# A change to a kernel

A Trainium2 kernel in raw Bass. Each change is traced through the code before it is run; then its result is given, and at the end why.

## The inputs

From the reference program:

~~~python
kernel_name = 'mk_decoder_preln_d1_seqx_r4_05b178'
~~~

The reference program's inputs, by name, type and shape:

~~~text
x: float32 [8, 256, 512]
ctx_2048: float32 [8, 256, 512]
L0_attn_q_w: float32 [512, 512]
L0_attn_k_w: float32 [512, 512]
L0_attn_v_w: float32 [512, 512]
L0_attn_g_w: float32 [512, 512]
L0_attn_out_w: float32 [512, 512]
L0_attn_fc1_w: float32 [512, 2048]
L0_attn_fc1_b: float32 [2048]
L0_attn_fc2_w: float32 [2048, 512]
L0_attn_fc2_b: float32 [512]
L0_attn_retn_norm_w: float32 [512]
L0_attn_final_norm_w: float32 [512]
L0_xattn_time_decay: float32 [512]
L0_xattn_time_first: float32 [512]
L0_ffn_gate_w: float32 [16, 512]
L0_ffn_expert_bias: float32 [16]
L0_ffn_w_gate: float32 [16, 256, 512]
L0_ffn_w_up: float32 [16, 256, 512]
L0_ffn_w_down: float32 [16, 512, 256]
L0_ffn_sw_gate: float32 [256, 512]
L0_ffn_sw_up: float32 [256, 512]
L0_ffn_sw_down: float32 [512, 256]
~~~

## The kernel

This version passes the check below. Parts that the changes do not touch are left out, as marked.

~~~python
from contextlib import ExitStack
import numpy as np
import concourse.bass as bass
from concourse import mybir
F32 = mybir.dt.float32
F32R = mybir.dt.float32r
ALU = mybir.AluOpType
ACT = mybir.ActivationFunctionType
AX_X = mybir.AxisListType.X
P = 128
B, S, D = 8, 256, 512
NT = B * S // P
ST = S // P
KC = D // P
H = 16
DH = D // H
HG = P // DH
HALF = H // 2
# ... lines 19 to 22 left out
IC = I // P
TB = 512
NB = B * S // TB
BT = TB // P
EPS = 1e-5
NEG = -1e38
PASSES = ((0, 0), (0, 1), (1, 0))
def bcast(ap, shape):
    return ap.to_broadcast(shape)
def attention_phase(nc, a, acc, ident):
    with ExitStack() as ctx:
        def sb(name, shape, dt=F32):
            return ctx.enter_context(nc.sbuf_tensor(name + "_sb", shape, dt))
        def sem(name):
            return ctx.enter_context(nc.semaphore(name))
# ... lines 38 to 44 stand in the diff
        sin = sb("sin_t", [P, ST, DH])
        rnw = sb("retn_w", [P, KC])
        xin = sb("xin", [P, ST, D])
        h = sb("h_rows", [P, ST, D])
        hT = sb("hT_halves", [P, 2, ST, KC, P], F32R)
# ... lines 50 to 74 stand in the diff
        half_set = sem("a_half_set")
        x_loaded = sem("a_x_loaded")
        bn_made = sem("a_bn_made")
        bn_passed = sem("a_bn_passed")
        stats_made = sem("a_stats_made")
        ln_step = sem("a_ln_step")
        h_made = sem("a_h_made")
        hT_up = sem("a_hT_up")
        hT_hi = sem("a_hT_hi")
        hT_lo = sem("a_hT_lo")
        proj_up = sem("a_proj_up")
# ... lines 86 to 89 left out
        qkT_up = sem("a_qkT_up")
        qkT_copied = sem("a_qkT_copied")
        scores_up = sem("a_scores_up")
        scores_masked = sem("a_scores_masked")
        o_up = sem("a_o_up")
        o_copied = sem("a_o_copied")
        o_squared = sem("a_o_squared")
        nv = sem("a_norm_dve")
        ng = sem("a_norm_pool")
        on_gated = sem("a_on_gated")
        oT_up = sem("a_oT_up")
        oT_hi = sem("a_oT_hi")
# ... lines 102 to 139 stand in the diff
                    var = mv[:, :, 1]
                    ve, rstd, t, s = (lnc[:, k, :] for k in range(4))
                    n = LN * b
                    pool.wait_ge(stats_made, ST * (b + 1))
                    if not (isinstance(b, int) and b == 0):
                        pool.wait_ge(h_made, b)
                    pool.tensor_tensor(ve, var, eps[:, 0:ST], ALU.add).then_inc(ln_step, 1)
                    pool.wait_ge(ln_step, n + 1)
                    pool.tensor_tensor(rstd, ve, mhalf[:, 0:ST], ALU.pow).then_inc(ln_step, 1)
                    pool.wait_ge(ln_step, n + 2)
                    pool.tensor_tensor(t, rstd, rstd, ALU.mult).then_inc(ln_step, 1)
                    pool.wait_ge(ln_step, n + 3)
                    pool.tensor_tensor(ve, t, var, ALU.mult).then_inc(ln_step, 1)
                    pool.wait_ge(ln_step, n + 4)
                    pool.tensor_tensor(t, ve, eps[:, 0:ST], ALU.add).then_inc(ln_step, 1)
                    pool.wait_ge(ln_step, n + 5)
                    pool.tensor_tensor(ve, t, mhalf[:, 0:ST], ALU.pow).then_inc(ln_step, 1)
                    pool.wait_ge(ln_step, n + 6)
                    pool.tensor_tensor(s, rstd, ve, ALU.mult).then_inc(ln_step, 1)
# ... lines 159 to 183 stand in the diff
                    if more:
                        ln_scales(b + 1)
                        rotate(b + 1, 0, 0)
                        rotate(b + 1, 0, 1)
                    norm(b)
                    if more:
                        rotate(b + 1, 1, 0)
                        rotate(b + 1, 1, 1)
                ln_scales(0)
                for st in range(ST):
                    rotate(0, st, 0)
                    rotate(0, st, 1)
                turn(0, True)
                with pool.Fori(1, B - 1) as b:
                    turn(b, True)
# ... lines 199 to 229 stand in the diff
                        act.wait_ge(o_up, 2 * b + half + 1)
                        act.wait_ge(on_gated, b)
                        act.activation(o[:, :, half * HALF:(half + 1) * HALF, :],
                                       yps[:, :, 0:HALF * (DH + 1)].rearrange("p s (h d) -> p s h d", h=HALF),
                                       ACT.Copy).then_inc(o_copied, 1)
                    act.wait_ge(o_copied, 2 * b + 2)
                    act.wait_ge(oT_up, ST * b)
                    act.activation(on[:, :, :].rearrange("p s (h d) -> p (s h) d", h=H),
# ... lines 238 to 254 stand in the diff
                turn(B - 1, False)
            @block.vector
            def _(dve):
                def ln_stats(b):
                    dve.wait_ge(x_loaded, 16 * (b + 1))
                    for st in range(ST):
                        dve.bn_stats(st6[:, st, :], xin[:, st, :]).then_inc(bn_made, 1)
                    dve.wait_ge(bn_made, ST * b + ST).then_inc(bn_passed, 1)
                    for st in range(ST):
                        dve.bn_aggr(mv[:, st, :], st6[:, st, :]).then_inc(stats_made, 1)
                def ln_rows(b):
                    dve.wait_ge(ln_step, LN * (b + 1))
                    dve.wait_ge(hT_up, ST * b)
                    for st in range(ST):
                        dve.tensor_scalar(acc[:, bass.ds(ST * b + st, 1), :].rearrange("p a d -> p (a d)"),
                                          xin[:, st, :], mv[:, st, 0:1], lnc[:, 1, st:st + 1],
                                          ALU.subtract, ALU.mult)
                        last = dve.tensor_scalar(h[:, st, :], xin[:, st, :], mv[:, st, 0:1],
                                                 lnc[:, 3, st:st + 1], ALU.subtract, ALU.mult)
                    last.then_inc(h_made, 1)
                def hT_rest(b, st):
                    dve.wait_ge(hT_hi, ST * b + st + 1)
                    dve.tensor_tensor(hT[:, 1, st, :, :], xps[:, st, :].rearrange("p (k t) -> p k t", k=KC),
                                      hT[:, 0, st, :, :].bitcast(F32), ALU.subtract).then_inc(hT_lo, 1)
                def rotate(b, st, w):
                    n = 2 * ST * b + 2 * st + w
                    dve.wait_ge(proj_up, 4 * (ST * b + st) + w + 1)
                    if not (isinstance(n, int) and n == 0):
                        dve.wait_ge(qk_rotated, n)
                    src = pps[:, w, :].rearrange("p (h d) -> p h d", h=H)
                    dve.tensor_tensor(tcos[:, :].rearrange("p (h d) -> p h d", h=H), src,
                                      bcast(cos[:, st:st + 1, :], [P, H, DH]), ALU.mult)
                    pair = pps[:, w, :].rearrange("p (h d t) -> p h d t", h=H, t=2)
                    swap = tsin[:, :].rearrange("p (h d t) -> p h d t", h=H, t=2)
                    sign = sin[:, st:st + 1, :].rearrange("p s (d t) -> p s d t", t=2)
                    for t in range(2):
                        last = dve.tensor_tensor(swap[:, :, :, t], pair[:, :, :, 1 - t],
                                                 bcast(sign[:, :, :, t], [P, H, DH // 2]), ALU.mult)
                    last.then_inc(rot_read, 1)
                def masks(b, half):
                    for j in range(HALF):
                        hh = half * HALF + j
                        dve.wait_ge(scores_up, H * b + hh + 1)
                        if j == 0:
                            dve.wait_ge(o_up, 2 * b + half)
                        x = hh % 2
                        dve.tensor_tensor(scm[:, j, 0:2 * P], xps[:, x, 0:2 * P],
                                          mask[:, hh, :, :].rearrange("p a t -> p (a t)"), ALU.mult)
# ... lines 303 to 312 stand in the diff
                                             op0=ALU.mult, op1=ALU.max).then_inc(nv, 1)
                    dve.wait_ge(nv, n + 2)
                    dve.tensor_scalar(t, t, 1.0, None, ALU.max).then_inc(nv, 1)
                    dve.wait_ge(nv, n + 3)
                    dve.reciprocal(den, t).then_inc(nv, 1)
                    dve.wait_ge(nv, n + 4)
                    dve.tensor_tensor(aa, den, invn[:, :, :], ALU.mult).then_inc(nv, 1)
                    dve.wait_ge(o_squared, b + 1)
# ... lines 321 to 328 stand in the diff
                                            [P, ST * H, DH]), ALU.mult).then_inc(nv, 1)
                def out_rows(b):
                    for st in range(ST):
                        dve.wait_ge(oT_hi, ST * b + st + 1)
                        dve.tensor_tensor(oT[:, 1, st, :, :], xps[:, st, :].rearrange("p (k t) -> p k t", k=KC),
                                          oT[:, 0, st, :, :].bitcast(F32), ALU.subtract).then_inc(oT_lo, 1)
                    for st in range(ST):
                        row = acc[:, bass.ds(ST * b + st, 1), :].rearrange("p a d -> p (a d)")
                        dve.wait_ge(out_up, ST * b + st + 1)
                        dve.wait_ge(h_made, b + 1)
                        dve.tensor_tensor(row, yps[:, st, :], row, ALU.add).then_inc(r_added, 1)
                def turn(b, more):
                    if more:
                        ln_stats(b + 1)
                    masks(b, 0)
                    if more:
                        ln_rows(b + 1)
                        hT_rest(b + 1, 0)
                        rotate(b + 1, 0, 0)
                    masks(b, 1)
                    if more:
                        rotate(b + 1, 0, 1)
# ... lines 351 to 376 stand in the diff
                turn(B - 1, False)
            @block.tensor
            def _(pe):
                def hT_turn(b, st):
                    pe.wait_ge(h_made, b + 1)
                    if st == 0 and not isinstance(b, int):
                        pe.wait_ge(scores_masked, H * (b - 1) + HALF - 1)
                    elif not isinstance(b, int):
                        pe.wait_ge(scores_masked, H * (b - 1) + H - 1)
                    for k in range(KC):
                        last = pe.transpose(xps[:, st, k * P:(k + 1) * P], h[:, st, k * P:(k + 1) * P],
                                            ident[:, :])
                    last.then_inc(hT_up, 1)
                def project(b, st, w):
                    if w == 0:
                        pe.wait_ge(hT_lo, ST * b + st + 1)
                    if w < 2:
                        n = 2 * ST * b + 2 * st + w
                        if not (isinstance(n, int) and n < 2):
# ... lines 396 to 398 left out
                    for n, (i, j) in enumerate(PASSES):
                        for k in range(KC):
                            last = pe.matmul(pps[:, w, :], hT[:, i, st, k, :], whl[:, j, w, k, :],
                                             start=(n == 0 and k == 0), stop=(n == 2 and k == KC - 1))
                    last.then_inc(proj_up, 1)
                def qkT_turn(b, u):
                    w, st = u // ST, u % ST
                    pe.wait_ge(qk_rotated, 2 * ST * b + 2 * st + w + 1)
                    if u >= 2:
                        pe.wait_ge(qkT_copied, 2 * ST * b + u - 1)
                    for k in range(KC):
                        last = pe.transpose(xps[:, u % 2, k * P:(k + 1) * P], qk[:, w, st, k * P:(k + 1) * P],
                                            ident[:, :])
                    last.then_inc(qkT_up, 1)
                def scores(b, half):
                    for hh in range(half * HALF, (half + 1) * HALF):
                        if hh < 2:
# ... lines 416 to 426 stand in the diff
                    pe.wait_ge(v_copied, ST * b + ST)
                    if half == 0:
                        pe.wait_ge(r_added, ST * b)
                    else:
                        pe.wait_ge(o_copied, 2 * b + 1)
                    n = DH + 1
                    for j in range(HALF):
                        hh = half * HALF + j
                        pe.matmul(yps[:, 0, j * n:(j + 1) * n], scm[:, j, 0:P], v[:, 0, hh, :],
                                  start=True, stop=True)
                        pe.matmul(yps[:, 1, j * n:(j + 1) * n], scm[:, j, P:2 * P], v[:, 0, hh, :],
                                  start=True, stop=False)
                        last = pe.matmul(yps[:, 1, j * n:(j + 1) * n], scm[:, j, 2 * P:3 * P], v[:, 1, hh, :],
                                         start=False, stop=True)
                    last.then_inc(o_up, 1)
                def out_proj(b):
                    pe.wait_ge(on_gated, b + 1)
                    for st in range(ST):
                        if st == 0:
                            pe.wait_ge(scores_masked, H * b + H)
                        for k in range(KC):
                            last = pe.transpose(xps[:, st, k * P:(k + 1) * P], on[:, st, k * P:(k + 1) * P],
                                                ident[:, :])
                        last.then_inc(oT_up, 1)
                    pe.wait_ge(o_copied, 2 * b + 2)
                    for st in range(ST):
                        pe.wait_ge(oT_lo, ST * b + st + 1)
                        for n, (i, j) in enumerate(PASSES):
                            for k in range(KC):
                                last = pe.matmul(yps[:, st, :], oT[:, i, st, k, :], whl[:, j, 4, k, :],
                                                 start=(n == 0 and k == 0), stop=(n == 2 and k == KC - 1))
                        last.then_inc(out_up, 1)
                def turn(b, more):
# ... lines 460 to 462 left out
                    if more:
# ... lines 464 to 467 left out
                    if more:
                        project(b + 1, 0, 1)
                    values(b, 1)
                    if more:
                        project(b + 1, 0, 2)
                        project(b + 1, 0, 3)
                        hT_turn(b + 1, 1)
# ... lines 475 to 486 stand in the diff
                turn(B - 1, False)
def columns_phase(nc, weight, acc, ident, cols):
    with ExitStack() as ctx:
        def sb(name, shape, dt=F32):
            return ctx.enter_context(nc.sbuf_tensor(name + "_sb", shape, dt))
        def sem(name):
            return ctx.enter_context(nc.semaphore(name))
        sq = sb("c_squares", [P, D])
        ms = sb("c_sums", [P, 2])
        sc = sb("c_scales", [P, 3, 2])
        consts = sb("c_consts", [P, 3])
        h = sb("c_rows", [P, 2, D])
        w = sb("c_weight", [P, D])
        xps = ctx.enter_context(nc.psum_tensor("c_ps", [P, 2, 512], F32))
        const_set = sem("c_const_set")
        w_loaded = sem("c_w_loaded")
# ... lines 503 to 513 left out
        with nc.Block() as block:
            @block.sync
            def _(sp):
                sp.dma_start(w[:, :], weight.partition_broadcast(P)).then_inc(w_loaded, 16)
            @block.gpsimd
            def _(pool):
# ... lines 520 to 522 left out
                def scale(t, par):
                    s = [sc[:, k, par:par + 1] for k in range(3)]
                    pool.wait_ge(squared, t + 1)
                    pool.tensor_tensor(s[0], ms[:, par:par + 1], consts[:, 0:1], ALU.mult).then_inc(sc_step, 1)
                    pool.wait_ge(sc_step, 3 * t + 1)
                    pool.tensor_tensor(s[1], s[0], consts[:, 1:2], ALU.add).then_inc(sc_step, 1)
                    pool.wait_ge(sc_step, 3 * t + 2)
                    pool.tensor_tensor(s[2], s[1], consts[:, 2:3], ALU.pow).then_inc(sc_step, 1)
# ... lines 531 to 537 left out
            def _(act):
# ... lines 539 to 541 left out
                def hi(t, par):
                    act.wait_ge(h_up, t + 1).then_inc(act_passed, 1)
                    act.activation(place(0, t), xps[:, par, :].rearrange("p (k t) -> p k t", k=KC),
                                   ACT.Copy).then_inc(hi_made, 1)
# ... lines 546 to 557 left out
            def _(dve):
                def turn(t, par, first=False):
# ... lines 560 to 562 left out
                    dve.scalar_tensor_tensor(out=h[:, par, :], in0=rows(t), scalar=sc[:, 2, par:par + 1],
                                             in1=w[:, :], op0=ALU.mult, op1=ALU.mult).then_inc(h_made, 1)
                def lo(t, par):
                    dve.wait_ge(hi_made, t + 1)
                    dve.tensor_tensor(place(1, t), xps[:, par, :].rearrange("p (k t) -> p k t", k=KC),
                                      place(0, t).bitcast(F32), ALU.subtract).then_inc(lo_made, 1)
                dve.wait_ge(w_loaded, 16)
# ... lines 570 to 592 left out
def expert_phase(nc, tag, count, gated, w_dram, acc, cols, cw=None, norm_w=None, bias=None, out=None):
    NU = 2 if gated else 1
    W1 = NU * KC * I
    WC = W1 + IC * D
    Q = WC // NB
    func = ACT.Silu if gated else ACT.Gelu_apprx_tanh
    with ExitStack() as ctx:
        def sb(name, shape, dt=F32):
            return ctx.enter_context(nc.sbuf_tensor(f"{tag}_{name}_sb", shape, dt))
        def sem(name):
            return ctx.enter_context(nc.semaphore(f"{tag}_{name}"))
        raw = sb("w_raw", [P, WC])
        whl = sb("w_halves", [P, 2, 2, WC], F32R)
        sil = sb("silu", [P, IC, TB])
        hid = sb("hidden", [P, IC, TB])
        hh = sb("hidden_halves", [P, 2, 2, IC, TB], F32R)
# ... lines 609 to 612 left out
        const_loaded = sem("const_loaded")
        w_loaded = sem("w_loaded")
        w_scaled = sem("w_scaled")
        w_hi = sem("w_hi")
        w_lo = sem("w_lo")
# ... lines 618 to 634 left out
        with nc.Block() as block:
            @block.sync
            def _(sp):
                if nw is not None:
                    sp.dma_start(nw[:, :], norm_w).then_inc(const_loaded, 16)
                    sp.wait_ge(const_loaded, 16)
                    sp.dma_start(b1[:, :], bias).then_inc(const_loaded, 16)
                sp.dma_start(raw[:, :], w_dram[0]).then_inc(w_loaded, 16)
                with sp.Fori(1, count) as e:
                    sp.wait_ge(w_lo, SPLIT * e)
                    sp.dma_start(raw[:, :], w_dram[e]).then_inc(w_loaded, 16)
# ... lines 646 to 652 left out
            def _(pool):
                def w_rest(e, par, q):
                    at = slice(q * Q, (q + 1) * Q)
                    pool.wait_ge(w_hi, SPLIT * e + q + 1)
                    pool.tensor_tensor(whl[:, par, 1, at], raw[:, at], whl[:, par, 0, at].bitcast(F32),
                                       ALU.subtract).then_inc(w_lo, 1)
                def w_scale(e):
                    pool.wait_ge(w_loaded, 16 * (e + 1))
                    w = raw[:, 0:W1].rearrange("p (k n) -> p k n", k=KC)
                    pool.tensor_tensor(w, w, bcast(nw[:, :].rearrange("p (k o) -> p k o", o=1), [P, KC, I]),
                                       ALU.mult).then_inc(w_scaled, 1)
                def hidden_rest(n, par):
                    for c in range(IC):
                        pool.wait_ge(hid_hi, IC * n + c + 1)
                        pool.tensor_tensor(hh[:, par, 1, c, :], hid[:, c, :], hh[:, par, 0, c, :].bitcast(F32),
                                           ALU.subtract).then_inc(hid_lo, 1)
# ... lines 669 to 675 left out
                if nw is not None:
                    pool.wait_ge(const_loaded, 32)
# ... lines 678 to 686 left out
            def _(act):
                def w_first(e, par, q):
                    at = slice(q * Q, (q + 1) * Q)
                    if q == 0:
                        act.wait_ge(w_loaded, 16 * (e + 1))
                        if nw is not None:
                            act.wait_ge(w_scaled, e + 1)
                    act.activation(whl[:, par, 0, at], raw[:, at], ACT.Copy).then_inc(w_hi, 1)
                def hidden(e, j, par, first=False):
                    n = NB * e + j
                    for c in range(IC):
# ... lines 698 to 702 left out
                        else:
                            act.wait_ge(const_loaded, 32).then_inc(act_passed, 1)
                            act.activation(hid[:, c, :], gps[:, c, 0, :], func,
                                           bias=b1[:, bass.ds(IC * e + c, 1)]).then_inc(hid_made, 1)
                    for c in range(IC):
# ... lines 708 to 710 left out
                        act.activation(hh[:, j % 2, 0, c, :], hid[:, c, :], ACT.Copy).then_inc(hid_hi, 1)
# ... lines 712 to 728 left out
            def _(dve):
# ... lines 730 to 736 left out
                def add(e, j):
                    n = NB * e + j
                    for t in range(BT):
                        dve.wait_ge(down_up, BT * n + t + 1)
                        row = acc[:, BT * j + t, :]
                        if cw is None:
                            dve.tensor_tensor(row, dps[:, t, :], row, ALU.add).then_inc(added, 1)
                        else:
                            weight = cw[:, bass.ds(e, 1), BT * j + t:BT * j + t + 1]
                            dve.scalar_tensor_tensor(out=row, in0=dps[:, t, :],
                                                     scalar=weight.rearrange("p a b -> p (a b)"), in1=row,
                                                     op0=ALU.mult, op1=ALU.add).then_inc(added, 1)
# ... lines 749 to 761 left out
            def _(pe):
                def first(e, j, par):
                    n = NB * e + j
                    if j == 0:
                        pe.wait_ge(w_lo, SPLIT * (e + 1))
# ... lines 767 to 798 left out
                if nw is not None:
                    pe.wait_ge(const_loaded, 32)
# ... lines 801 to 808 left out
def ffn_wkv_phase(nc, a, acc, ident, cols, cw):
# ... lines 810 to 816 left out
    with ExitStack() as ctx:
        def sb(name, shape, dt=F32):
            return ctx.enter_context(nc.sbuf_tensor(f"k_{name}_sb", shape, dt))
        def sem(name):
            return ctx.enter_context(nc.semaphore(f"k_{name}"))
# ... lines 822 to 826 left out
        hh = sb("hidden_halves", [P, 2, 2, IC, TB], F32R)
# ... lines 828 to 831 left out
        kT = sb("kT", [P, KC, S])
        vT = sb("vT", [P, KC, S])
        pp = sb("pp", [P, KC, S + 1])
        av = sb("aa", [P, KC, S + 1])
# ... lines 836 to 866 left out
        xps = ctx.enter_context(nc.psum_tensor("k_x_ps", [P, ST, 512], F32))
        const_loaded = sem("const_loaded")
# ... lines 869 to 928 left out
        with nc.Block() as block:
            @block.sync
            def _(sp):
                def load_w(n, e1_, e2_):
                    if e1_ is not None:
                        sp.wait_ge(w1_lo, n + 2)
                        sp.dma_start(raw1[:, :], a["ffn_w"][e1_, :, 0:W1]).then_inc(w1_loaded, 16)
                    if e2_ is not None:
                        sp.wait_ge(w2_lo, n + 1)
                        sp.dma_start(raw2[:, :], a["ffn_w"][e2_, :, W1:W1 + W2]).then_inc(w2_loaded, 16)
# ... lines 939 to 959 left out
                for n, (dst, src) in enumerate(loads):
                    sp.dma_start(dst, src).then_inc(const_loaded, 16)
                    sp.wait_ge(const_loaded, 16 * (n + 1))
# ... lines 963 to 990 left out
            def _(pool):
# ... lines 992 to 996 left out
                def w1_rest(n, par):
                    pool.wait_ge(w1_hi, n + 1)
                    pool.tensor_tensor(w1h[:, par, 1, :], raw1[:, :], w1h[:, par, 0, :].bitcast(F32),
                                       ALU.subtract).then_inc(w1_lo, 1)
                def w2_rest(n, par):
                    pool.wait_ge(w2_hi, n + 1)
                    pool.tensor_tensor(w2h[:, par, 1, :], raw2[:, :], w2h[:, par, 0, :].bitcast(F32),
                                       ALU.subtract).then_inc(w2_lo, 1)
                def hidden_rest(n, par):
                    for c in range(IC):
                        pool.wait_ge(hid_hi, IC * n + c + 1)
                        pool.tensor_tensor(hh[:, par, 1, c, :], hid[:, c, :], hh[:, par, 0, c, :].bitcast(F32),
                                           ALU.subtract).then_inc(hid_lo, 1)
                def scales(b, ln, stats, step):
                    pool.wait_ge(stats, 2 * ST * (b + 1))
                    pool.tensor_tensor(rstd[:, ln, 0, :], mv[:, ln, :, 1], consts[:, 0, :], ALU.add).then_inc(step, 1)
                    pool.wait_ge(step, 2 * b + 1)
                    pool.tensor_tensor(rstd[:, ln, 1, :], rstd[:, ln, 0, :], consts[:, 1, :], ALU.pow).then_inc(step, 1)
                def differences(b):
                    pool.wait_ge(pp_made, b + 1)
                    pool.tensor_tensor(e2b[:, :, :], kT[:, :, :], pp[:, :, 1:S + 1], ALU.subtract).then_inc(d2_made, 1)
                def differences_out(b):
                    pool.wait_ge(d4_made, b + 1)
                    pool.tensor_tensor(e1[:, :, :], pp[:, :, 0:S], e1[:, :, :], ALU.subtract).then_inc(d3_made, 1)
                def values(b):
                    pool.wait_ge(v_loaded, 16 * (b + 1))
                    pool.wait_ge(exps, 4 * b + 4)
                    pool.tensor_tensor(kT[:, :, :], e2b[:, :, :], vT[:, :, :], ALU.mult).then_inc(bv_made, 1)
                def values_out(b):
                    if not (known(b) and b == 0):
                        pool.wait_ge(cols_lo, ST * b)
                        pool.wait_ge(logits_up, b)
                    pool.tensor_tensor(t1[:, :, :], e2[:, :, :], vT[:, :, :], ALU.mult).then_inc(n2_made, 1)
                def denominator(b):
                    pool.wait_ge(bb_made, b + 1)
                    pool.wait_ge(aa_made, b + 1)
                    pool.tensor_tensor(e1b[:, :, :], e1[:, :, :], bv[:, :, 0:S], ALU.mult).then_inc(d_made, 1)
                    pool.wait_ge(d_made, 2 * b + 1)
                    pool.tensor_tensor(e1b[:, :, :], e1b[:, :, :], e2[:, :, :], ALU.add).then_inc(d_made, 1)
# ... lines 1036 to 1081 left out
            def _(act):
                def w1_first(n, par):
# ... lines 1084 to 1086 left out
                    act.activation(w1h[:, par, 0, :], raw1[:, :], ACT.Copy).then_inc(w1_hi, 1)
                def w2_first(n, par):
# ... lines 1089 to 1091 left out
                    act.activation(w2h[:, par, 0, :], raw2[:, :], ACT.Copy).then_inc(w2_hi, 1)
                def hidden(n, s, hb):
                    for c in range(IC):
# ... lines 1095 to 1097 left out
                        act.wait_ge(const_loaded, 96).then_inc(act_passed, 1)
                        act.activation(hid[:, c, :], gps[:, c, :], ACT.Gelu_apprx_tanh,
                                       bias=b1[:, bass.ds(IC * QS * hb + IC * s + c, 1)]).then_inc(hid_made, 1)
                    for c in range(IC):
# ... lines 1102 to 1104 left out
                        act.activation(hh[:, s % 2, 0, c, :], hid[:, c, :], ACT.Copy).then_inc(hid_hi, 1)
# ... lines 1106 to 1113 left out
                def x_columns(b):
                    act.wait_ge(y_made, b + 1)
                    for st in range(ST):
                        act.wait_ge(cols_up, ST * b + st + 1)
                        act.activation(xT[:, st, :, :], xps[:, st, :].rearrange("p (k t) -> p k t", k=KC),
                                       ACT.Copy).then_inc(xT_copied, 1)
                def logit_exps(b):
                    act.wait_ge(logits_up, b + 1)
                    act.activation(score[:, :, :], xps[:, 0, 0:ST * NE].rearrange("p (s e) -> p s e", s=ST),
                                   ACT.Exp, scale=-1.0).then_inc(logits_exp, 1)
# ... lines 1124 to 1144 left out
                act.wait_ge(const_loaded, 96)
                act.activation(dexp[:, :], decay[:, :], ACT.Exp).then_inc(decay_exp, 1)
                act.activation(b2h[:, 0, :], b2[:, :], ACT.Copy).then_inc(b2_hi, 1)
                act.wait_ge(const_set, 8)
                act.activation(oneh[:, :], one[:, :], ACT.Copy).then_inc(b2_hi, 1)
# ... lines 1150 to 1171 left out
            def _(dve):
# ... lines 1173 to 1178 left out
                def ln_rows(b, ln, step, made):
                    dve.wait_ge(step, 2 * b + 2)
                    for st in range(ST):
                        dve.tensor_scalar(kr[ln][:, st, :], rows(b, st), mv[:, ln, st, 0:1],
                                          rstd[:, ln, 1, st:st + 1], ALU.subtract, ALU.mult).then_inc(made, 1)
                def x1(b):
                    dve.wait_ge(x_loaded, 16 * (b + 1))
                    for st in range(ST):
                        dve.tensor_tensor(rows(b, st), rows(b, st), xin[:, st, :], ALU.add).then_inc(x_added, 1)
                    dve.wait_ge(x_added, ST * b + ST).then_inc(passed, 1)
                    stats(b, 0, ln1_stats)
                def y_rows(b):
                    for st in range(ST):
                        dve.wait_ge(y_up, ST * b + st + 1)
                        dve.tensor_tensor(rows(b, st), xps[:, st, :], rows(b, st), ALU.add).then_inc(y_added, 1)
# ... lines 1194 to 1230 left out
                def quotient(b):
                    dve.wait_ge(aa_made, b + 1)
                    dve.wait_ge(d_made, 2 * b + 1)
                    dve.tensor_tensor(e1[:, :, :], e1[:, :, :], av[:, :, 0:S], ALU.mult).then_inc(y_step, 1)
                    dve.wait_ge(n2_made, b + 1)
                    dve.wait_ge(y_step, 3 * b + 1)
                    dve.tensor_tensor(e1[:, :, :], e1[:, :, :], t1[:, :, :], ALU.add).then_inc(y_step, 1)
# ... lines 1238 to 1240 left out
                    dve.tensor_tensor(e1[:, :, :], e1[:, :, :], e1b[:, :, :], ALU.mult).then_inc(y_made, 1)
                def turned_halves(b):
                    for st in range(ST):
                        dve.wait_ge(xT_copied, ST * b + st + 1)
                        dve.tensor_scalar(place(0, b, st), xT[:, st, :, :], 1.0, None, ALU.mult).then_inc(cols_hi, 1)
                    for st in range(ST):
                        dve.wait_ge(cols_hi, ST * b + st + 1)
                        dve.tensor_tensor(place(1, b, st), xT[:, st, :, :], place(0, b, st).bitcast(F32),
                                          ALU.subtract).then_inc(cols_lo, 1)
                def routed(b):
                    n = RS * b
                    dve.wait_ge(logits_exp, b + 1)
                    dve.tensor_scalar(score[:, :, :], score[:, :, :], 1.0, None, ALU.add).then_inc(route, 1)
# ... lines 1254 to 1280 left out
                def add(n, j):
                    if not (known(n) and n < 1):
                        dve.wait_ge(added, BT * n)
                    for t in range(BT):
                        dve.wait_ge(down_up, BT * n + t + 1)
                        row = acc[:, bass.ds(BT * j + t, 1), :].rearrange("p a d -> p (a d)")
                        dve.tensor_tensor(row, dps[:, t, :], row, ALU.add).then_inc(added, 1)
# ... lines 1288 to 1315 left out
                dve.wait_ge(const_loaded, 96)
                dve.wait_ge(const_set, 8)
                dve.tensor_scalar(dexp[:, :], dexp[:, :], -1.0, None, ALU.mult).then_inc(passed, 1)
# ... lines 1319 to 1442 left out
def build(nc, a, out, stop=9):
    with ExitStack() as ctx:
        acc = ctx.enter_context(nc.sbuf_tensor("acc", [P, NT, D], F32))
        ident = ctx.enter_context(nc.sbuf_tensor("identity", [P, P], F32))
# ... lines 1447 to 1512 left out
~~~

## The check

Each version is built for the chip and then run in the instruction-level simulator with its race detector on. The run must end, and the outputs must be finite and agree with the reference within bounds. A version can fail by a data race, a semaphore race, a deadlock, NaN or inf, wrong values, a read of memory that it has not written, or a refusal by the build. The simulator fills memory that was never written with NaN and refuses most reads of bytes that still belong to an earlier tile. The race detector takes semaphore waits and drains, with what follows from them, as order. Queue order serves between TensorE's matmuls and transposes, except in the row-tile case below; on another engine it does not order a compute instruction's write after an earlier compute instruction's read, whatever the distance. It also counts as data races, when nothing orders them, two engines on one PSUM bank and 32-partition quadrant, reads included; two matmuls from different row tiles of one tiling mode into one bank and quadrant; and two Pool instructions in which different Q7 cores both read or both write the same 16 partitions, the cores being counted from each operand's start partition. A wait on an engine's compute instruction covers its earlier compute instructions. Most reads of SBUF or PSUM bytes last written under another tensor's name are refused, padding included.

## Change 1, to the kernel above

~~~diff
--- before.py
+++ after.py
@@ -38,7 +38,6 @@
         NW = 5
         whl = sb("attn_w_halves", [P, 2, NW, KC, D], F32R)
         scm = sb("scores_masked_sb", [P, HALF, 3 * P])
-        wraw = scm[:, :, :].rearrange("p h n -> p (h n)")[:, 0:KC * D].rearrange("p (k n) -> p k n", k=KC)
         mask = sb("decay_mask", [P, H, 2, P])
         invn = sb("inv_mask_norm", [P, ST, H])
         cos = sb("cos_t", [P, ST, DH])
@@ -50,25 +49,31 @@
         tcos = sb("rot_cos", [P, D])
         tsin = sb("rot_sin", [P, D])
         qk = sb("qk_rows", [P, 2, ST, D])
-        qkT = sb("qk_cols", [P, 2, KC, S])
+        qT = sb("q_cols", [P, KC, S])
+        kT = sb("k_cols", [P, HG, KC, S])
+        wraw = [scm[:, :, :].rearrange("p h n -> p (h n)")[:, 0:KC * D].rearrange("p (k n) -> p k n", k=KC),
+                qk[:, :, :, :].rearrange("p w s d -> p (w s) d")]
         v = sb("v_and_ones", [P, ST, H, DH + 1])
         gate = sb("gate_rows", [P, ST, D])
         o = sb("o_and_denom", [P, ST, H, DH + 1])
         on = sb("o_normed", [P, ST, D])
-        oT = sb("oT_halves", [P, 2, ST, KC, P], F32R)
+        oT = hT
         st6 = sb("bn6", [P, ST, 6])
         mv = sb("mean_var", [P, ST, 2])
         lnc = sb("ln_consts", [P, 4, ST])
         mhalf = sb("minus_half", [P, ST * H])
         eps = sb("eps_t", [P, ST * H])
-        inv_dh = sb("inv_dh", [P, ST * H])
         sm = sb("norm_small", [P, 6, ST, H])
         xps = ctx.enter_context(nc.psum_tensor("x_ps", [P, 2, 512], F32))
         yps = ctx.enter_context(nc.psum_tensor("y_ps", [P, 2, 512], F32))
         pps = ctx.enter_context(nc.psum_tensor("proj_ps", [P, 4, 512], F32))
-        const_loaded = sem("a_const_loaded")
-        w_loaded = sem("a_w_loaded")
-        w_scaled = sem("a_w_scaled")
+        rnw_loaded = sem("a_rnw_loaded")
+        ident_loaded = sem("a_ident_loaded")
+        rot_loaded = [sem("a_cos_loaded"), sem("a_sin_loaded")]
+        invn_loaded = sem("a_invn_loaded")
+        mask_loaded = sem("a_mask_loaded")
+        w_loaded = [sem("a_w_even_loaded"), sem("a_w_odd_loaded")]
+        zeros_set = sem("a_zeros_set")
         w_hi = sem("a_w_hi")
         w_lo = sem("a_w_lo")
         ones_set = sem("a_ones_set")
@@ -102,38 +107,35 @@
         oT_lo = sem("a_oT_lo")
         out_up = sem("a_out_up")
         r_added = sem("a_r_added")
-        NV, NG, LN = 7, 6, 7
+        NV, LN = 11, 7
         xd = a["x"].rearrange("(b s p) d -> b p s d", p=P, s=ST)
         with nc.Block() as block:
             @block.sync
             def _(sp):
-                sp.dma_start(rnw[:, :], a["retn_w"]).then_inc(const_loaded, 16)
+                def load_w(n):
+                    sp.dma_start(wraw[n % 2], a["attn_w"][n]).then_inc(w_loaded[n % 2], 16)
                 sp.dma_start(xin[:, :, :], xd[0]).then_inc(x_loaded, 16)
-                for n in range(NW):
-                    if n:
-                        sp.wait_ge(w_lo, n)
-                    sp.dma_start(wraw, a["attn_w"][n]).then_inc(w_loaded, 16)
-                    if n == 0:
-                        sp.wait_ge(const_loaded, 16)
-                        sp.dma_start(ident[:, :], a["ident"]).then_inc(const_loaded, 16)
-                        sp.wait_ge(const_loaded, 32)
-                        sp.dma_start(cos[:, :, :], a["cos"]).then_inc(const_loaded, 16)
-                        sp.wait_ge(const_loaded, 48)
-                        sp.dma_start(sin[:, :, :], a["sin"]).then_inc(const_loaded, 16)
-                        sp.wait_ge(const_loaded, 64)
-                        sp.dma_start(invn[:, :, :], a["inv_norm"]).then_inc(const_loaded, 16)
-                        sp.wait_ge(const_loaded, 80)
-                        sp.dma_start(mask[:, :, :, :], a["mask"]).then_inc(const_loaded, 16)
+                sp.dma_start(rnw[:, :], a["retn_w"]).then_inc(rnw_loaded, 16)
+                load_w(0)
+                sp.dma_start(ident[:, :], a["ident"]).then_inc(ident_loaded, 16)
+                load_w(1)
+                sp.dma_start(cos[:, :, :], a["cos"]).then_inc(rot_loaded[0], 16)
+                sp.dma_start(sin[:, :, :], a["sin"]).then_inc(rot_loaded[1], 16)
+                sp.dma_start(invn[:, :, :], a["inv_norm"]).then_inc(invn_loaded, 16)
+                for n in range(2, NW):
+                    sp.wait_ge(w_lo, n - 1)
+                    load_w(n)
+                sp.dma_start(mask[:, :, :, :], a["mask"]).then_inc(mask_loaded, 16)
                 with sp.Fori(1, B) as b:
                     sp.wait_ge(h_made, b)
                     sp.dma_start(xin[:, :, :], xd[b]).then_inc(x_loaded, 16)
             @block.gpsimd
             def _(pool):
-                pool.memset(v[:, :, :, DH:DH + 1], 1.0).then_inc(ones_set, 1)
                 pool.memset(mhalf[:, :], -0.5).then_inc(half_set, 1)
                 pool.memset(eps[:, :], EPS).then_inc(half_set, 1)
-                pool.memset(inv_dh[:, :], 1.0 / DH).then_inc(half_set, 1)
-                pool.wait_ge(half_set, 3)
+                pool.memset(v[:, :, :, DH:DH + 1], 1.0).then_inc(ones_set, 1)
+                pool.memset(kT[:, :, :, :], 0.0).then_inc(zeros_set, 1)
+                pool.wait_ge(half_set, 2)
                 def heads(t):
                     return t[:, :].rearrange("p (s h) -> p s h", s=ST)
                 def ln_scales(b):
@@ -159,25 +161,16 @@
                 def rotate(b, st, w):
                     n = 2 * ST * b + 2 * st + w
                     pool.wait_ge(rot_read, n + 1)
-                    pool.wait_ge(qkT_up, 2 * ST * b)
+                    if isinstance(b, int) and b == 0:
+                        pool.wait_ge(w_lo, NW - 1)
+                    else:
+                        pool.wait_ge(qkT_up, 2 * ST * b)
                     pool.tensor_tensor(qk[:, w, st, :], tcos[:, :], tsin[:, :], ALU.add)\
                         .then_inc(qk_rotated, 1)
                 def norm(b):
-                    aa, ms, t, u, sc = (sm[:, k, :, :] for k in (1, 2, 3, 4, 5))
-                    n = NG * b
-                    pool.wait_ge(nv, NV * b + 6)
-                    pool.tensor_tensor(t, aa, aa, ALU.mult).then_inc(ng, 1)
-                    pool.wait_ge(ng, n + 1)
-                    pool.tensor_tensor(u, t, ms, ALU.mult).then_inc(ng, 1)
-                    pool.wait_ge(ng, n + 2)
-                    pool.tensor_tensor(t, u, heads(inv_dh), ALU.mult).then_inc(ng, 1)
-                    pool.wait_ge(ng, n + 3)
-                    pool.tensor_tensor(u, t, heads(eps), ALU.add).then_inc(ng, 1)
-                    pool.wait_ge(ng, n + 4)
-                    pool.tensor_tensor(t, u, heads(mhalf), ALU.pow).then_inc(ng, 1)
-                    pool.wait_ge(ng, n + 5)
-                    pool.tensor_tensor(sc, t, aa, ALU.mult).then_inc(ng, 1)
-                    pool.wait_ge(nv, NV * b + 7)
+                    pool.wait_ge(nv, NV * b + 9)
+                    pool.tensor_tensor(sm[:, 3, :, :], sm[:, 4, :, :], heads(mhalf), ALU.pow).then_inc(ng, 1)
+                    pool.wait_ge(nv, NV * b + NV)
                     pool.wait_ge(g_made, ST * b + ST)
                     pool.tensor_tensor(on[:, :, :], on[:, :, :], gate[:, :, :], ALU.mult).then_inc(on_gated, 1)
                 def turn(b, more):
@@ -199,31 +192,44 @@
                 turn(B - 1, False)
             @block.scalar
             def _(act):
-                for n in range(NW):
-                    act.wait_ge(w_loaded, 16 * (n + 1))
+                def weight_first(n):
+                    act.wait_ge(w_loaded[n % 2], 16 * (n // 2 + 1))
                     if n < NW - 1:
-                        act.wait_ge(w_scaled, n + 1)
-                    act.activation(whl[:, 0, n, :, :], wraw, ACT.Copy).then_inc(w_hi, 1)
+                        act.wait_ge(rnw_loaded, 16)
+                        for k in range(KC):
+                            last = act.activation(whl[:, 0, n, k, :], wraw[n % 2][:, k, :], ACT.Copy,
+                                                  scale=rnw[:, k:k + 1])
+                    else:
+                        last = act.activation(whl[:, 0, n, :, :], wraw[n % 2], ACT.Copy)
+                    last.then_inc(w_hi, 1)
                 def hT_halves(b, st):
                     act.wait_ge(hT_up, ST * b + st + 1)
                     act.activation(hT[:, 0, st, :, :], xps[:, st, :].rearrange("p (k t) -> p k t", k=KC),
                                    ACT.Copy).then_inc(hT_hi, 1)
-                def v_and_gate(b, st):
+                def values_out(b, st):
                     u = 4 * (ST * b + st)
                     act.wait_ge(proj_up, u + 3)
                     act.wait_ge(o_up, ST * b)
                     act.activation(v[:, st, :, 0:DH], pps[:, 2, :].rearrange("p (h d) -> p h d", h=H),
                                    ACT.Copy).then_inc(v_copied, 1)
-                    act.wait_ge(proj_up, u + 4)
+                def gate_out(b, st):
+                    act.wait_ge(proj_up, 4 * (ST * b + st) + 4)
                     act.wait_ge(on_gated, b)
                     act.activation(gate[:, st, :], pps[:, 3, :], ACT.Silu).then_inc(g_made, 1)
                 def turn(b, more):
                     for u in range(2 * ST):
                         w, st = u // ST, u % ST
                         act.wait_ge(qkT_up, 2 * ST * b + u + 1)
-                        act.activation(qkT[:, w, :, st * P:(st + 1) * P],
-                                       xps[:, u % 2, :].rearrange("p (k t) -> p k t", k=KC),
-                                       ACT.Copy).then_inc(qkT_copied, 1)
+                        if w == 0:
+                            last = act.activation(qT[:, :, st * P:(st + 1) * P],
+                                                  xps[:, u % 2, :].rearrange("p (k t) -> p k t", k=KC), ACT.Copy)
+                        else:
+                            for g in range(HG):
+                                r = slice(DH * g, DH * (g + 1))
+                                last = act.activation(kT[r, g, :, st * P:(st + 1) * P],
+                                                      xps[r, u % 2, :].rearrange("p (k t) -> p k t", k=KC),
+                                                      ACT.Copy)
+                        last.then_inc(qkT_copied, 1)
                     if more:
                         hT_halves(b + 1, 0)
                     for half in range(2):
@@ -238,17 +244,28 @@
                                    o[:, :, :, 0:DH].rearrange("p s h d -> p (s h) d"),
                                    ACT.Square).then_inc(o_squared, 1)
                     if more:
-                        v_and_gate(b + 1, 0)
+                        values_out(b + 1, 0)
                         hT_halves(b + 1, 1)
-                        v_and_gate(b + 1, 1)
+                        gate_out(b + 1, 0)
+                        values_out(b + 1, 1)
+                        gate_out(b + 1, 1)
                     for st in range(ST):
                         act.wait_ge(oT_up, ST * b + st + 1)
                         act.activation(oT[:, 0, st, :, :], xps[:, st, :].rearrange("p (k t) -> p k t", k=KC),
                                        ACT.Copy).then_inc(oT_hi, 1)
+                weight_first(0)
+                weight_first(1)
+                hT_halves(0, 0)
+                weight_first(2)
+                weight_first(3)
                 act.wait_ge(ones_set, 1)
-                for st in range(ST):
-                    hT_halves(0, st)
-                    v_and_gate(0, st)
+                values_out(0, 0)
+                gate_out(0, 0)
+                hT_halves(0, 1)
+                weight_first(4)
+                values_out(0, 1)
+                gate_out(0, 1)
+                act.wait_ge(zeros_set, 1)
                 turn(0, True)
                 with act.Fori(1, B - 1) as b:
                     turn(b, True)
@@ -303,10 +320,9 @@
                         dve.tensor_tensor(scm[:, j, 2 * P:3 * P], xps[:, x, 2 * P:3 * P],
                                           mask[:, hh, 0, :], ALU.mult).then_inc(scores_masked, 1)
                 def norm(b):
-                    den, aa, ms, t = (sm[:, k, :, :] for k in (0, 1, 2, 3))
+                    den, aa, ms, t, u = (sm[:, k, :, :] for k in range(5))
                     n = NV * b
                     dve.wait_ge(o_copied, 2 * b + 2)
-                    dve.wait_ge(ng, NG * b)
                     dve.tensor_tensor(den, o[:, :, :, DH], invn[:, :, :], ALU.mult).then_inc(nv, 1)
                     dve.wait_ge(nv, n + 1)
                     dve.scalar_tensor_tensor(out=t, in0=den, scalar=-1.0, in1=den,
@@ -321,8 +337,16 @@
                     dve.wait_ge(nv, n + 5)
                     dve.tensor_reduce(ms, on[:, :, :].rearrange("p s (h d) -> p s h d", h=H), AX_X, ALU.add)\
                         .then_inc(nv, 1)
-                    dve.wait_ge(ng, NG * b + NG)
-                    dve.wait_ge(nv, n + 6)
+                    dve.tensor_tensor(u, aa, aa, ALU.mult).then_inc(nv, 1)
+                    dve.wait_ge(nv, n + 7)
+                    dve.tensor_tensor(t, u, ms, ALU.mult).then_inc(nv, 1)
+                    dve.wait_ge(nv, n + 8)
+                    dve.tensor_scalar(u, t, 1.0 / DH, EPS, ALU.mult, ALU.add).then_inc(nv, 1)
+                def normed(b):
+                    n = NV * b
+                    dve.wait_ge(ng, b + 1)
+                    dve.tensor_tensor(sm[:, 5, :, :], sm[:, 3, :, :], sm[:, 1, :, :], ALU.mult).then_inc(nv, 1)
+                    dve.wait_ge(nv, n + 10)
                     dve.tensor_tensor(on[:, :, :].rearrange("p s (h d) -> p (s h) d", h=H),
                                       o[:, :, :, 0:DH].rearrange("p s h d -> p (s h) d"),
                                       bcast(sm[:, 5, :, :].rearrange("p s (h o) -> p (s h) o", o=1),
@@ -351,26 +375,42 @@
                     norm(b)
                     if more:
                         hT_rest(b + 1, 1)
+                    normed(b)
+                    if more:
                         rotate(b + 1, 1, 0)
                         rotate(b + 1, 1, 1)
                     out_rows(b)
+                def weight_rest(n):
+                    dve.wait_ge(w_hi, n + 1)
+                    if n < NW - 1:
+                        for k in range(KC):
+                            last = dve.scalar_tensor_tensor(out=whl[:, 1, n, k, :], in0=wraw[n % 2][:, k, :],
+                                                            scalar=rnw[:, k:k + 1],
+                                                            in1=whl[:, 0, n, k, :].bitcast(F32),
+                                                            op0=ALU.mult, op1=ALU.subtract)
+                    else:
+                        last = dve.tensor_tensor(whl[:, 1, n, :, :], wraw[n % 2],
+                                                 whl[:, 0, n, :, :].bitcast(F32), ALU.subtract)
+                    last.then_inc(w_lo, 1)
                 ln_stats(0)
-                dve.wait_ge(const_loaded, 16)
-                for n in range(NW):
-                    dve.wait_ge(w_loaded, 16 * (n + 1))
-                    if n < NW - 1:
-                        dve.tensor_tensor(wraw, wraw,
-                                          bcast(rnw[:, :].rearrange("p (k o) -> p k o", o=1), [P, KC, D]),
-                                          ALU.mult).then_inc(w_scaled, 1)
-                    dve.wait_ge(w_hi, n + 1)
-                    dve.tensor_tensor(whl[:, 1, n, :, :], wraw, whl[:, 0, n, :, :].bitcast(F32),
-                                      ALU.subtract).then_inc(w_lo, 1)
-                dve.wait_ge(const_loaded, 96)
+                dve.wait_ge(w_loaded[0], 16)
+                dve.wait_ge(rnw_loaded, 16)
+                weight_rest(0)
                 ln_rows(0)
-                for st in range(ST):
-                    hT_rest(0, st)
-                    rotate(0, st, 0)
-                    rotate(0, st, 1)
+                dve.wait_ge(w_loaded[1], 16)
+                weight_rest(1)
+                hT_rest(0, 0)
+                weight_rest(2)
+                weight_rest(3)
+                for loaded in (*rot_loaded, invn_loaded):
+                    dve.wait_ge(loaded, 16)
+                rotate(0, 0, 0)
+                rotate(0, 0, 1)
+                hT_rest(0, 1)
+                weight_rest(4)
+                dve.wait_ge(mask_loaded, 16)
+                rotate(0, 1, 0)
+                rotate(0, 1, 1)
                 turn(0, True)
                 with dve.Fori(1, B - 1) as b:
                     turn(b, True)
@@ -416,11 +456,10 @@
                             pe.wait_ge(qkT_copied, 2 * ST * b + 2 * ST)
                         else:
                             pe.wait_ge(scores_masked, H * b + hh - 1)
-                        r = slice(DH * (hh % HG), DH * (hh % HG + 1))
-                        k = hh // HG
-                        pe.matmul(xps[:, hh % 2, 0:S], qkT[r, 1, k, 0:P], qkT[r, 0, k, :],
+                        g, k = hh % HG, hh // HG
+                        pe.matmul(xps[:, hh % 2, 0:S], kT[:, g, k, 0:P], qT[:, k, :],
                                   start=True, stop=True)
-                        pe.matmul(xps[:, hh % 2, S:S + P], qkT[r, 1, k, P:S], qkT[r, 0, k, P:S],
+                        pe.matmul(xps[:, hh % 2, S:S + P], kT[:, g, k, P:S], qT[:, k, P:S],
                                   start=True, stop=True).then_inc(scores_up, 1)
                 def values(b, half):
                     pe.wait_ge(scores_masked, H * b + (half + 1) * HALF)
@@ -475,12 +514,13 @@
                         for w in range(4):
                             project(b + 1, 1, w)
                     out_proj(b)
-                pe.wait_ge(const_loaded, 96)
-                pe.wait_ge(w_lo, NW)
+                pe.wait_ge(ident_loaded, 16)
                 for st in range(ST):
                     hT_turn(0, st)
                     for w in range(4):
+                        pe.wait_ge(w_lo, w + 1)
                         project(0, st, w)
+                pe.wait_ge(w_lo, NW)
                 turn(0, True)
                 with pe.Fori(1, B - 1) as b:
                     turn(b, True)
~~~

### Trace

1. The hunks, in order.
   - `wraw` becomes a list: an alias of `scm`, and an alias of `qk`.
   - `qkT` splits into `qT` [P,KC,S] and `kT` [P,HG,KC,S]. `oT = hT`. `inv_dh` goes. Constant and weight semaphores are split.
   - sync: loads are reordered, with a semaphore each.
   - Pool: `kT` memset; `rotate` gains a `w_lo` wait; `norm` shrinks to one pow.
   - ScalarE: `weight_first` with `scale=rnw`, `values_out`/`gate_out`, kT copies by 32-partition group, a new prologue.
   - VectorE: `norm`/`normed`, `weight_rest`, a new prologue.
   - TensorE: scores use K=128 with zeroed `kT`; finer prologue waits.

2. Space. Removed: qkT 8 KiB, oT 8 KiB, inv_dh 128 B. Added: qT [4,256] fp32 = 4 KiB, kT 4·4·256·4 = 16 KiB. Net growth is about 4 KiB. Known attention total in bytes: whl 2·5·4·512·4 = 81920; scm 8·384·4 = 12288; mask 16384; invn 128; cos and sin 256 each; rnw 16; xin 4096; h 4096; hT 2·2·4·128·4 = 8192; tcos and tsin 4096; qk 8192; qT 4096; kT 16384; v 2·16·33·4 = 4224; gate 4096; o 4224; on 4096; small ones about 1.3 KiB. Sum is near 178400. acc is 16·512·4 = 32768, ident 512, giving about 211680, against about 208 KiB. This is within 5 KiB, so exact bytes follow.

3. Exact: 81920+12288=94208; +16384=110592; +128=110720; +512=111232; +16=111248; +4096=115344; +4096=119440; +8192=127632; +2048+2048=131728; +8192=139920; +4096=144016; +16384=160400; +4224=164624; +4096=168720; +4224=172944; +4096=177040; st6 48, mv 16, lnc 32, mhalf 128, eps 128, sm 6·32·4=768: 178160. Plus acc and ident: 211440. The old total was 211440−20480+16384+128 = 207472. The remaining about 1,400 B must cover whatever `build` holds besides acc and ident; those lines are left out. With 32-byte padding rnw, st6 and mv add 48 B. The printed lines fit.

4. `wraw[1]`: qk viewed "p w s d -> p (w s) d" is [P,4,512]; 2·ST = 4 = KC. Both aliases write and read through their own tensor, so names agree. qk is first used by `rotate(0,0,0)` on Pool, which waits `w_lo >= NW-1 = 4`. Weights 1 and 3 live in qk; w_lo 4 means weights 0..3 are split, and each `weight_rest(n)` waits w_hi n+1, so the ScalarE reads are done and observed transitively. scm holds weights 0, 2, 4. First scm writer is VectorE `masks(0,0)`, later than `weight_rest(4)` on the same engine. Queue order does not order a write after an earlier VectorE read. `masks` waits scores_up >= 1; the TensorE stream waited `w_lo >= NW` before `turn(0)`, so the wait carries it. Closed.

5. Load reuse: `load_w(2)` waits w_lo 1, `load_w(3)` w_lo 2, `load_w(4)` w_lo 3. Semaphore w_loaded[0]: increments at n=0, 2, 4; load 2 is issued after w_lo 1, which follows w_loaded[0] >= 16. ScalarE waits 16, 32, 48; VectorE waits only w_loaded[0] 16, then w_hi, which carries the rest. w_loaded[1]: load 3 after w_lo 2, same.
   Does w_lo 1 cover all four k instructions? Only the last increments, and a wait covers earlier ones.

6. `weight_first` scale pointer rnw[:,k:k+1] is fp32 [P,1], waited by rnw_loaded. hi = round(raw·rnw) to F32R, and `weight_rest` computes raw·rnw − hi: legal. w=4 (output) is unscaled as before. VectorE inputs all start at partition 0.

7. Prologue order. VectorE: weight_rest(0) needs w_hi 1; ln_rows(0) needs ln_step 7 and hT_up 0; weight_rest(1); hT_rest(0,0) needs hT_hi 1; weight_rest(2), (3). ScalarE: weights 0, 1, hT_halves(0,0), weights 2, 3. weight 2 needs load 2, after w_lo 1: fine. TensorE: hT_turn(0,0), then w_lo w+1 with project(0,0,w). ScalarE values_out(0,0) needs proj_up 3, needing w_lo 3: weight_rest(3) also follows w_hi 4. project(0,0,0), (0,0,1) use n<2, no rotation wait. gate_out(0,0) needs w_lo 4. hT_halves(0,1) needs hT_turn(0,1), after project(0,0,3). Then weight_first(4): load 4 after w_lo 3. VectorE rotate(0,0,1) waits qk_rotated 1, on Pool w_lo 4: already reached. hT_rest(0,1) needs hT_hi 2; weight_rest(4). project(0,1,0) needs rot_read, present. values_out(0,1) needs proj_up 7. project(0,1,2) overwrites pps bank 2; its v_copied guard lies in lines 396 to 398, left out. No cycle. Pool's ln_scales(0) precedes all rotates.

8. Could the first `turn` deadlock at `normed`? VectorE norm(b) issues nv 1..9; Pool's pow waits nv NV*b+9. In Pool's turn: ln_scales(b+1), rotate(b+1,0,0), (0,1), norm(b), rotate(1,·). VectorE: rotate(0,1) precedes norm. Between norm and normed, hT_rest(b+1,1) waits hT_hi, whose ScalarE predecessor is values_out(b+1,0), needing proj_up u+3. TensorE hT_turn(b+1,1) follows project(b+1,0,3), whose pps bank 3 reuse needs g_made of tile (b,1), done earlier. But ScalarE now does gate_out(b+1,0) after hT_halves(b+1,1), and gate_out waits on_gated b, the previous turn's increment plus one? on_gated after b turns (0..b−1) is b; gate_out(b+1,0) waits `on_gated, b+1`, meaning norm(b) finished. It needs normed(b), which needs hT_rest(b+1,1), which needs hT_halves(b+1,1), now before gate_out. That is exactly why gate_out moved; closed. TensorE project(b+1,1,3) waits for g_made, and out_proj follows: no return edge.

9. nv counts: 1 den, 2 t, 3 t, 4 den, 5 aa, 6 ms, 7 u, 8 t, 9 u, 10 sc, 11 on: NV=11. The u write needs aa (n+5, waited). `t` at op 8 needs nv n+7, which covers ms (6). u at 9 reads t after n+8. Overwriting t: reciprocal read t at 4, waited. u write of op 7 against Pool's earlier read of u: ng b was waited in normed(b−1). The t write at op 2 against VectorE's op 10 read in the previous turn: nv n+1 covers it. aa write against op 10: covered. Pool's t write against reciprocal's read: nv 9. sm slot 5: the write after op 11's read is covered by later waits. Square into `on` waits oT_up. `on` read by reduce then written by normed: nv n+10 covers it. den write at op 1 with `ng` wait removed: den is read only by ops on VectorE, last aa (5), followed by waits. aa is no longer read by Pool.

10. `oT = hT`, the riskiest sharing. ScalarE in turn b writes hT[:,0,1] for b+1 at hT_halves(b+1,1); project(b+1,1,w) reads hT[:,·,1]. Then oT hi writes hT[:,0,st] after oT_up ST*b+st+1, whose transposes follow the projections on TensorE, so all projections of b+1 are read. Does the semaphore of the transposes cover earlier matmuls? Yes. VectorE out_rows writes hT[:,1] after oT_hi. Next, hT_halves(b+2,0) writes hT[:,0,0] while out_proj(b) matmuls read it: hT_up for b+2 comes later in the TensorE stream than out_proj(b). VectorE's out_rows subtract reads hT[:,0]; ScalarE's next hT_halves write over it needs order: hT_up needs TensorE having waited oT_lo. VectorE's hT_rest write follows hT_hi. Closed.
   The semaphore order for oT_lo, hT_lo is distinct. Closed.

11. kT: memset on all partitions, then ScalarE writes diagonal blocks kT[r,g,...] after zeros_set. Partition r starts 0, 32, 64, 96, 32 lanes: legal. PSUM read at r likewise. Off-diagonals stay zero. TensorE reads kT zeros: qkT_copied by ScalarE carries zeros_set. Matmul kT[:,g,k,0:P] K=128, M=128, N=256; head hh uses k=hh//4, g=hh%4: same rows. Operands are fp32, as before. xps read by the fourth copy: last.then_inc covers. The kT write of turn b+1 against scores reads of b: qkT_up is later in TensorE. PSUM xps banks: `qkT_turn` u>=2 waits qkT_copied. u<2 in turn 0: xps[0] written while VectorE hT_rest(0,0) reads it? qk_rotated 1 depends on rotate after hT_rest(0,0). u=1 waits qk_rotated 3+..., rotate(0,1,·), after hT_rest(0,1). Closed.

12. Constants: the mask wait precedes masks; invn waited; pe ident waited. Pool's old wait of 3 on half_set becomes 2, matching two memsets. Semaphore race: ones_set and half_set have single engines; mask_loaded and others are single loads. x_loaded loop: load b waits h_made b, after x_loaded observed. Pool memsets on v: ScalarE writes 0:DH, another column. xin load 1 overwrites after h_made. st6 writes are unchanged. TensorE hT_turn(0,1): VectorE/ScalarE xps bank 1 unused before. yps and `Square` waits are unchanged.

13. Weighing: no fault follows. The riskiest new access is hT shared as oT; it closes by `act.wait_ge(oT_up, ST * b + st + 1)` behind the projections. Residual risk is space, about 1,400 B left for unseen allocations. The forecast is a pass.

Verdict before the run: it passes the check (chance of passing: 80 in 100).

### Result

The version passed the check.

## Why change 1 passed

A near version deadlocked:

~~~text
DeadlockException: Deadlock detected!
simulate(): machine quiescent with 10 timeline(s) still parked — deadlock:
  Core 0: DVE waits for ACT, ACT waits for PL, PL waits for DVE.
  The program has branches, so an instruction said to be still to come may never run.
  Core 0: DVE is stuck at I-590 (TensorTensor, kernel.py:289): a_hT_hi (Sem120) is 3 and must be >= 4. ACT I-307 (Activation, kernel.py:207) would add 1, but comes 1 instruction after I-305, where ACT is stuck; 2 more instructions would add to it.
[cut]
~~~

From that version to this one:

~~~diff
--- before.py
+++ after.py
@@ -207,5 +207,5 @@
                     act.activation(hT[:, 0, st, :, :], xps[:, st, :].rearrange("p (k t) -> p k t", k=KC),
                                    ACT.Copy).then_inc(hT_hi, 1)
-                def v_and_gate(b, st):
+                def values_out(b, st):
                     u = 4 * (ST * b + st)
                     act.wait_ge(proj_up, u + 3)
@@ -213,5 +213,6 @@
                     act.activation(v[:, st, :, 0:DH], pps[:, 2, :].rearrange("p (h d) -> p h d", h=H),
                                    ACT.Copy).then_inc(v_copied, 1)
-                    act.wait_ge(proj_up, u + 4)
+                def gate_out(b, st):
+                    act.wait_ge(proj_up, 4 * (ST * b + st) + 4)
                     act.wait_ge(on_gated, b)
                     act.activation(gate[:, st, :], pps[:, 3, :], ACT.Silu).then_inc(g_made, 1)
@@ -244,7 +245,9 @@
                                    ACT.Square).then_inc(o_squared, 1)
                     if more:
-                        v_and_gate(b + 1, 0)
+                        values_out(b + 1, 0)
                         hT_halves(b + 1, 1)
-                        v_and_gate(b + 1, 1)
+                        gate_out(b + 1, 0)
+                        values_out(b + 1, 1)
+                        gate_out(b + 1, 1)
                     for st in range(ST):
                         act.wait_ge(oT_up, ST * b + st + 1)
@@ -257,8 +260,10 @@
                 weight_first(3)
                 act.wait_ge(ones_set, 1)
-                v_and_gate(0, 0)
+                values_out(0, 0)
+                gate_out(0, 0)
                 hT_halves(0, 1)
                 weight_first(4)
-                v_and_gate(0, 1)
+                values_out(0, 1)
+                gate_out(0, 1)
                 act.wait_ge(zeros_set, 1)
                 turn(0, True)
~~~

The tight place is the handshake between ScalarE, Pool and VectorE inside `turn`. Change 1 puts `hT_rest(b + 1, 1)` on VectorE between `norm(b)` and `normed(b)`.

That subtraction waits for `hT_hi`. Pool cannot increment `on_gated` for turn b until `nv` reaches `NV * b + NV`, whose last two increments come from `normed(b)`. So ScalarE must issue `hT_halves(b + 1, 1)` before anything that waits for `on_gated` b + 1. This version does so: `values_out(b + 1, 0)`, then `hT_halves(b + 1, 1)`, then `gate_out(b + 1, 0)`.

The near version kept `act.wait_ge(on_gated, b)` inside `v_and_gate(b + 1, 0)`, ahead of `hT_halves(b + 1, 1)`. Its message shows the cycle "DVE waits for ACT, ACT waits for PL, PL waits for DVE". `a_hT_hi` is 3 and must be 4, which is `ST * 1 + 1 + 1`, tile (1, 1) in the first turn. ACT I-307, which would supply it, comes after I-305, where ACT is stuck; that is likely the Silu with the `on_gated` wait, since the part of the message shown does not print that semaphore.

The kernel before the change had the same `v_and_gate` order. It was safe because VectorE finished all of `norm(b)` before `hT_rest(b + 1, 1)`. The rule comes from the code's wait graph, confirmed by the message.

The trace in hindsight. The forecast was right. Step 8 decided it: it traced `gate_out(b+1,0)` through `on_gated` b+1, `normed(b)`, `hT_rest(b+1,1)` and back to `hT_halves(b+1,1)`, which is the near version's cycle.

Step 1 is false in "with a semaphore each": the five weight loads share two semaphores, as step 5 then works out.

Steps 7 and 8 rest partly on left-out lines for the reuse guards of `pps`; step 8's "needs g_made" is a guess there. The byte total of 211440 recounts correctly, but the roughly 1,400 B left for unseen allocations rested on left-out lines. The pass settles that the build accepts the space and that the sharing of `hT` as `oT` raises no simulator fault. Nothing here was run on the chip.

To carry over. When work on one engine is split so that another tile's step falls between its halves, check that no engine supplying that step first waits for a result of the second half.
